# Transformer layer with causal rotary attention and a LoRA feed-forward

A Trainium2 kernel in Tile, and a series of changes to it. Each change is traced through the code, then its result is given.

Every large matrix product is done as seven half-size products (`PRODUCTS`) on TensorE, summed in up to four PSUM accumulators that ScalarE and VectorE drain. In the first phase a loop over 32 units of 21 ticks interleaves the next unit's q, k and v slabs with the current unit's two head pairs: scores, exponentials, transposes, values, and a store to `attn` in DRAM. In each tick `run` emits the `"pe"` entries, then the filler product, then the remaining events. The second phase loops over 16 slabs, doing output projection, two normalizations, feed-forward with LoRA and bias, and the final normalization with residual. Pools are stacked from the left and right ends of SBUF, and semaphores derived from the tile accesses order the engines and DMAs.

## The inputs

The reference program's inputs, by name, type and shape:

~~~text
L0_attn_hidden_states: float32 [8, 512, 1024]
L0_attn_Wq: float32 [1024, 1024]
L0_attn_Wk: float32 [1024, 1024]
L0_attn_Wv: float32 [1024, 1024]
L0_attn_Wo: float32 [1024, 1024]
L0_ffn_weight: float32 [1024, 1024]
L0_ffn_bias: float32 [1024]
L0_ffn_lora_A: float32 [3, 16, 1024]
L0_ffn_lora_B: float32 [3, 1024, 16]
L0_ffn_lora_start_indices: int32 [4]
~~~

## The kernel

This version passes the check below.

~~~python
from collections import defaultdict
from contextlib import ExitStack
import concourse.bass as bass
import concourse.tile as tile
from concourse import mybir
from concourse.bass import ts
from concourse.masks import make_identity
from concourse._compat import with_exitstack
F32 = mybir.dt.float32
I32 = mybir.dt.int32
AF = mybir.ActivationFunctionType
ALU = mybir.AluOpType
PSUM = bass.MemoryType.PSUM
DRAM = bass.MemoryType.DRAM
P = 128
B, S, E = 8, 512, 1024
HEADS, HD = 16, 64
NT = S // P
NK = E // P
NH = NK // 2
HT = S // 2
NQUAD = HEADS // 4
HALF = 512
NLORA, RANK = 3, 16
NR = NLORA * RANK
EPS = 1e-5
MASK_VAL = -1e9
ALL = slice(None)
PRODUCTS = [
    ("L11", "R11", "a"),
    ("S2", "T2", "b"),
    ("S1", "T1", "c"),
    ("S3", "T3", "b"),
    ("L12", "R21", "a"),
    ("L22", "T4", "d"),
    ("S4", "R22", "c"),
]
NP = len(PRODUCTS)
class Product:
    def __init__(self, nc, pool, tmp, shape, name, mm, dest, extra=None):
        self.nc, self.pool, self.tmp, self.shape, self.name = nc, pool, tmp, shape, name
        self.mm, self.dest, self.extra = mm, dest, extra or {}
        self.acc, self.t = {}, {}
    def product(self, n):
        left, right, a = PRODUCTS[n]
        first = a not in self.acc
        if first:
            self.acc[a] = self.pool.tile(self.shape, F32, tag="acc", name=f"acc{a}_{self.name}")
        self.mm(self.acc[a], left, right, first, self.extra.get(n))
    def _tmp(self, n):
        self.t[n] = self.tmp.tile(self.shape, F32, tag=n, name=f"{n}_{self.name}")
        return self.t[n]
    def drain(self, n):
        nc, t, acc = self.nc, self.t, self.acc
        add = lambda out, x, a: nc.vector.tensor_tensor(out, acc[a], x, op=ALU.add)
        if n == 1:
            nc.scalar.copy(self._tmp("p1"), acc["a"])
        elif n == 2:
            add(self._tmp("u2"), t["p1"], "b")
        elif n == 4:
            add(self._tmp("u3"), t["p1"], "b")
            add(self.dest(1, 1), t["u3"], "c")
        elif n == 5:
            nc.scalar.copy(self.dest(0, 0), acc["a"])
        elif n == 6:
            add(self.dest(1, 0), t["u3"], "d")
        elif n == 7:
            add(self.dest(0, 1), t["u2"], "c")
@with_exitstack
def sandwich_kernel(
    ctx: ExitStack,
    tc: tile.TileContext,
    x: bass.AP,
    wq: bass.AP,
    wk: bass.AP,
    wv: bass.AP,
    wo: bass.AP,
    wf: bass.AP,
    lora_a: bass.AP,
    lora_b: bass.AP,
    bias: bass.AP,
    starts: bass.AP,
    rope: bass.AP,
    lora_idx: bass.AP,
    out: bass.AP,
):
    nc = tc.nc
    ctx.enter_context(tc.manual_schedule())
    const = ctx.enter_context(tc.tile_pool(name="const", bufs=1))
    dram = ctx.enter_context(tc.tile_pool(name="dram", bufs=1, space=DRAM))
    ident = const.tile([P, P], F32, name="ident")
    make_identity(nc, ident)
    eps = const.tile([P, 1], F32, name="eps")
    nc.gpsimd.memset(eps, EPS)
    eps_sd = const.tile([P, 1], F32, name="eps_sd")
    def moments(pool, src, mv, name):
        st = pool.tile([P, 2, 6], F32, tag="bnst", name=f"bnst_{name}")
        for g in range(2):
            nc.vector.bn_stats(st[:, g, :], src[:, ts(g, HALF)])
        nc.vector.bn_aggr(mv, st)
    def rstd_of(pool, var, n, name):
        sd = pool.tile([P, n], F32, tag="sd", name=f"sd_{name}")
        nc.scalar.activation(sd, var, AF.Sqrt, bias=eps, scale=1.0)
        rs = pool.tile([P, n], F32, tag="rstd", name=f"rstd_{name}")
        nc.vector.reciprocal(rs, sd)
        return rs
    def normed(dst, src, mean, rs):
        nc.vector.tensor_scalar(dst, src, mean, rs, op0=ALU.subtract, op1=ALU.mult)
    def left_sums(L, s1, s2, s4):
        L11, L12, L21, L22 = (L[f"L{n}"] for n in ("11", "12", "21", "22"))
        L.update(S1=s1, S2=s2, S3=L21, S4=s4)
        return [
            lambda eng, k=ALL: eng.tensor_tensor(s1[:, k], L21[:, k], L22[:, k], op=ALU.add),
            lambda eng, k=ALL: eng.tensor_tensor(s2[:, k], s1[:, k], L11[:, k], op=ALU.subtract),
            lambda eng, k=ALL: eng.tensor_tensor(L21[:, k], L11[:, k], L21[:, k], op=ALU.subtract),
            lambda eng, k=ALL: eng.tensor_tensor(s4[:, k], L12[:, k], s2[:, k], op=ALU.subtract),
        ]
    def right_sums(eng, R, t1, t2, t3, t4):
        eng.tensor_tensor(t1, R["R12"], R["R11"], op=ALU.subtract)
        eng.tensor_tensor(t2, R["R22"], t1, op=ALU.subtract)
        eng.tensor_tensor(t3, R["R22"], R["R12"], op=ALU.subtract)
        eng.tensor_tensor(t4, R["R21"], t2, op=ALU.subtract)
        R.update(T1=t1, T2=t2, T3=t3, T4=t4)
    attn = [dram.tile([P, NK, S], F32, name=f"attn_{b}") for b in range(B)]
    phase_a = ExitStack()
    streams = ExitStack()
    qkvp = phase_a.enter_context(tc.tile_pool(name="qkv", bufs=2))
    work = phase_a.enter_context(tc.tile_pool(name="work", bufs=2))
    small = phase_a.enter_context(tc.tile_pool(name="small", bufs=4))
    ac = phase_a.enter_context(tc.tile_pool(name="ac", bufs=1))
    ps_p = phase_a.enter_context(tc.tile_pool(name="ps_p", bufs=3, space=PSUM))
    ps_s = phase_a.enter_context(tc.tile_pool(name="ps_s", bufs=1, space=PSUM))
    ps_t = phase_a.enter_context(tc.tile_pool(name="ps_t", bufs=2, space=PSUM))
    ps_v = phase_a.enter_context(tc.tile_pool(name="ps_v", bufs=1, space=PSUM))
    xp = streams.enter_context(tc.tile_pool(name="xp", bufs=4, side="right"))
    xtp = streams.enter_context(tc.tile_pool(name="xtp", bufs=2, side="right"))
    wp = streams.enter_context(tc.tile_pool(name="wp", bufs=2, side="right"))
    pw = streams.enter_context(tc.tile_pool(name="pw", bufs=2, side="right"))
    xs, rs_x, mv_x = {}, {}, {}
    def load_x(b, t):
        xs[b, t] = xp.tile([P, E], F32, tag="x", name=f"x_{b}_{t}")
        nc.sync.dma_start(out=xs[b, t], in_=x[b, ts(t, P), :])
    def stats_x(b, t):
        if t % 2 == 0:
            mv_x[b, t // 2] = small.tile([P, 2, 2], F32, tag="mv", name=f"mv_{b}_{t}")
        moments(small, xs[b, t], mv_x[b, t // 2][:, t % 2, :], f"{b}_{t}")
    def rstd_x(b, h):
        rs_x[b, h] = rstd_of(small, mv_x[b, h][:, :, 1], 2, f"x{b}_{h}")
    def norm_x(b, t):
        h, c = divmod(t, 2)
        normed(xs[b, t], xs[b, t], mv_x[b, h][:, c, 0:1], rs_x[b, h][:, c : c + 1])
    xr = {}
    def open_xt(b):
        xr[b] = {
            n: xtp.tile([P, NH, HT], F32, tag=n, name=f"{n}_{b}")
            for n in ("R11", "R12", "R21", "R22", "T1", "T2", "T4")
        }
    def transpose_x(b, t, g):
        pt = ps_t.tile([P, NH, P], F32, tag="tp", name=f"ptx_{b}_{t}_{g}")
        for k in range(NH):
            nc.tensor.transpose(pt[:, k, :], xs[b, t][:, ts(NH * g + k, P)], ident)
        return pt
    def keep_xt(b, t, g, pt):
        j, c = divmod(t, 2)
        nc.scalar.copy(xr[b][f"R{g + 1}{j + 1}"][:, :, ts(c, P)], pt)
    def sums_x(b, eng):
        R = xr[b]
        right_sums(eng, R, R["T1"], R["T2"], R["R12"], R["T4"])
    def prepare_x(b):
        ev = defaultdict(list)
        for t in range(NT):
            ev[t].append(lambda t=t: load_x(b, t))
        ev[8].append(lambda: open_xt(b))
        for t in range(NT):
            ev[6 + 2 * t + (t // 2) * 6].append(lambda t=t: stats_x(b, t))
        for h in range(2):
            ev[10 + 10 * h].append(lambda h=h: rstd_x(b, h))
            for c in range(2):
                ev[12 + 10 * h + c].append(lambda h=h, c=c: norm_x(b, 2 * h + c))
        at = [20, 22, 23, 30, 32, 33, 41, 43]
        for n in range(8):
            t, g = divmod(n, 2)
            ev[at[n]].append(("pe", lambda t=t, g=g: transpose_x(b, t, g)))
            ev[at[n]].append(("post", lambda pt, t=t, g=g: keep_xt(b, t, g, pt)))
        ev[46].append(lambda: sums_x(b, nc.gpsimd))
        return ev
    cos = ac.tile([P, S], F32, name="cos")
    sin = ac.tile([P, S], F32, name="sin")
    mask = ac.tile([P, S], F32, name="mask")
    w_in = {"q": wq, "k": wk, "v": wv}
    ws = {}
    def slab_of(n):
        u, w = divmod(n, 3)
        return u, "qkv"[w]
    N_SLABS = 3 * B * NQUAD
    def load_w(n):
        if n >= N_SLABS:
            return
        u, w = slab_of(n)
        raw = wp.tile([P, 2, 2, NH, P], F32, tag="raw", bufs=3, name=f"w{w}_{u}")
        nc.sync.dma_start(out=raw, in_=w_in[w][u % NQUAD])
        ws[n] = {f"L{i + 1}{j + 1}": raw[:, i, j] for i in range(2) for j in range(2)}
    def sums_w(n, eng):
        if n >= N_SLABS:
            return
        u, w = slab_of(n)
        c = wp.tile([P, 3, NH, P], F32, tag="sums", name=f"s{w}_{u}")
        for op in left_sums(ws[n], c[:, 0], c[:, 1], c[:, 2]):
            op(eng)
    heads = {}
    def open_heads(u):
        heads[u] = {
            "q": qkvp.tile([P, 2, S], F32, tag="q", name=f"q_{u}"),
            "k": qkvp.tile([P, 2, S], F32, tag="k", name=f"k_{u}"),
            "v": qkvp.tile([P, NT, 2 * P], F32, tag="v", name=f"v_{u}"),
        }
    def slab(n):
        u, w = slab_of(n)
        R, L = xr[u // NQUAD], ws[n]
        name = f"{w}{u}"
        if w == "v":
            def mm(acc, left, right, first, _):
                for c in range(2):
                    for k in range(NH):
                        nc.tensor.matmul(
                            acc[:, ts(c, P)],
                            lhsT=R[right][:, k, ts(c, P)],
                            rhs=L[left][:, k, :],
                            start=(first and c == 0 and k == 0),
                            stop=True,
                            skip_group_check=True,
                        )
            def dest(i, j):
                return heads[u]["v"][:, 2 * j : 2 * j + 2, ts(i, P)]
            return Product(nc, ps_p, pw, [P, HT], name, mm, dest), None
        eo = [pw.tile([P, S], F32, tag="eo"[i] + "w", name=f"{'eo'[i]}{name}") for i in range(2)]
        def mm(acc, left, right, first, _):
            for k in range(NH):
                nc.tensor.matmul(
                    acc,
                    lhsT=L[left][:, k, :],
                    rhs=R[right][:, k, :],
                    start=(first and k == 0),
                    stop=True,
                    skip_group_check=True,
                )
        return Product(nc, ps_p, pw, [P, HT], name, mm, lambda i, j: eo[i][:, ts(j, HT)]), eo
    def rotate(n, eo, step, m):
        u, w = slab_of(n)
        e, o = eo
        if step == 0:
            for i in range(4):
                m[i] = pw.tile([P, S], F32, tag=f"m{i}", bufs=1, name=f"m{i}{w}_{u}")
            nc.vector.tensor_tensor(m[0], e, cos, op=ALU.mult)
            nc.vector.tensor_tensor(m[1], o, sin, op=ALU.mult)
            nc.gpsimd.tensor_tensor(m[0], m[0], m[1], op=ALU.add)
        elif step == 1:
            nc.vector.tensor_tensor(m[2], o, cos, op=ALU.mult)
            nc.vector.tensor_tensor(m[3], e, sin, op=ALU.mult)
            nc.gpsimd.tensor_tensor(m[2], m[2], m[3], op=ALU.add)
        else:
            for c in range(2):
                for h in range(4):
                    r = (h % 2) * HD + c * 32
                    nc.sync.dma_start(
                        out=heads[u][w][r : r + 32, h // 2, :],
                        in_=m[2 * c][h * 32 : (h + 1) * 32, :],
                    )
    class Pair:
        def __init__(self, u, i):
            self.u, self.i = u, i
            self.name = f"{u}_{i}"
            self.pr, self.sm, self.ps = {}, {}, {}
        def scores(self, qbs):
            qT, kT = heads[self.u]["q"], heads[self.u]["k"]
            ps = ps_s.tile([P, 2, S], F32, tag="s", name=f"s_{self.name}_{qbs[0]}")
            at = 0
            for qb in qbs:
                L = (qb + 1) * P
                for j in range(2):
                    r = slice(j * HD, (j + 1) * HD)
                    nc.tensor.matmul(
                        ps[:, j, at : at + L],
                        lhsT=qT[r, self.i, ts(qb, P)],
                        rhs=kT[r, self.i, :L],
                        start=True,
                        stop=True,
                    )
                self.ps[qb] = ps[:, :, at : at + L]
                at += L
        def exps(self, qbs):
            pr = work.tile([P, 2, S], F32, tag="pr", bufs=4, name=f"pr_{self.name}_{qbs[0]}")
            at = 0
            for qb in qbs:
                L = (qb + 1) * P
                v = self.pr[qb] = pr[:, :, at : at + L]
                at += L
                nm = small.tile([P, 2], F32, tag="nm", name=f"nm_{self.name}_{qb}")
                sm = self.sm[qb] = small.tile([P, 2], F32, tag="sm", name=f"sm_{self.name}_{qb}")
                for j in range(2):
                    nc.vector.tensor_tensor_reduce(
                        out=v[:, j, :],
                        in0=self.ps[qb][:, j, :],
                        in1=mask[:, S - L :],
                        scale=-1.0 / HD**0.5,
                        scalar=3.0e38,
                        op0=ALU.add,
                        op1=ALU.min,
                        accum_out=nm[:, j : j + 1],
                    )
                    nc.scalar.activation(
                        v[:, j, :], v[:, j, :], AF.Exp,
                        bias=nm[:, j : j + 1], scale=-1.0, accum_out=sm[:, j : j + 1],
                    )
        def scale(self, qbs):
            for qb in qbs:
                rs = small.tile([P, 2], F32, tag="rs", name=f"rs_{self.name}_{qb}")
                nc.vector.reciprocal(rs, self.sm[qb])
                for j in range(2):
                    v = self.pr[qb][:, j, :]
                    nc.scalar.mul(v, v, rs[:, j : j + 1])
        def transpose(self, qbs):
            if qbs[0] == 0:
                self.pT = [
                    work.tile([P, NT, S], F32, tag="pT", name=f"pT_{self.name}_{j}")
                    for j in range(2)
                ]
            self.pt = []
            for j in range(2):
                pt = ps_t.tile([P, NT, P], F32, tag="tp", name=f"ptp_{self.name}_{qbs[0]}_{j}")
                n = 0
                for qb in qbs:
                    for kb in range(qb + 1):
                        nc.tensor.transpose(pt[:, n, :], self.pr[qb][:, j, ts(kb, P)], ident)
                        n += 1
                self.pt.append(pt)
        def keep(self, qbs):
            for j in range(2):
                copy = nc.scalar.copy if j == 0 else nc.vector.tensor_copy
                if qbs[0] == 0:
                    copy(self.pT[j][:, 0, 0 : 2 * P], self.pt[j][:, 0:2, :])
                    copy(self.pT[j][:, 1, P : 2 * P], self.pt[j][:, 2, :])
                else:
                    (qb,) = qbs
                    copy(self.pT[j][:, : qb + 1, ts(qb, P)], self.pt[j][:, : qb + 1, :])
        def values(self):
            v = heads[self.u]["v"]
            self.po = po = ps_v.tile([P, S], F32, tag="v", name=f"po_{self.name}")
            for kb in range(NT):
                for j in range(2):
                    c = (2 * self.i + j) * HD
                    nc.tensor.matmul(
                        po[j * HD : (j + 1) * HD, kb * P :],
                        lhsT=v[:, kb, c : c + HD],
                        rhs=self.pT[j][:, kb, kb * P :],
                        start=(kb == 0),
                        stop=(kb == NT - 1),
                    )
        def store(self):
            b, quad = divmod(self.u, NQUAD)
            ao = work.tile([P, S], F32, tag="ao", name=f"ao_{self.name}")
            nc.vector.tensor_copy(ao, self.po)
            nc.sync.dma_start(out=attn[b][:, 2 * quad + self.i, :], in_=ao)
        def events(self):
            A, B2, C = (0, 1), (2,), (3,)
            return {
                0: [("pe", lambda: self.scores(A)), ("post", lambda _: self.exps(A))],
                2: [("pe", lambda: self.scores(B2)), ("post", lambda _: self.exps(B2))],
                3: [lambda: self.scale(A)],
                4: [
                    ("pe", lambda: self.transpose(A)), ("post", lambda _: self.keep(A)),
                    ("pe", lambda: self.scores(C)), ("post", lambda _: self.exps(C)),
                ],
                5: [lambda: self.scale(B2)],
                6: [("pe", lambda: self.transpose(B2)), ("post", lambda _: self.keep(B2))],
                7: [lambda: self.scale(C)],
                8: [("pe", lambda: self.transpose(C)), ("post", lambda _: self.keep(C))],
                10 + self.i: [("pe", self.values), ("post", lambda _: self.store())],
            }
    U = B * NQUAD
    events = defaultdict(list)
    PER = 3 * NP
    def run(tick, filler):
        evs = events.pop(tick, [])
        got = []
        for e in evs:
            if isinstance(e, tuple) and e[0] == "pe":
                got.append(e[1]())
        if filler:
            filler()
        got = iter(got)
        for e in evs:
            if not isinstance(e, tuple):
                e()
            elif e[0] == "post":
                e[1](next(got))
    def add(at, evs):
        for k, v in evs.items():
            events[at + k] += v
    pending = []
    def unit_filler(u, base):
        fill = {}
        for w in range(3):
            n = 3 * u + w
            cell = {}
            def go(p, n=n, w=w, cell=cell):
                if p == 0:
                    if w == 0:
                        open_heads(u)
                    cell["s"], cell["eo"] = slab(n)
                    load_w(n + 2)
                cell["s"].product(p)
                if p == 0:
                    while pending:
                        pending.pop()()
                if p:
                    cell["s"].drain(p)
                if p == 1:
                    sums_w(n + 1, nc.gpsimd)
                if p == NP - 1:
                    pending.append(lambda: cell["s"].drain(NP))
                    if cell["eo"] is not None:
                        m = {}
                        for k in range(3):
                            events[base + w * NP + NP + 1 + k].append(
                                lambda k=k: rotate(n, cell["eo"], k, m)
                            )
            for p in range(NP):
                fill[w * NP + p] = lambda p=p, go=go: go(p)
        return fill
    nc.scalar.activation(eps_sd, eps, AF.Sqrt)
    for t in range(NT):
        load_x(0, t)
        if t == 1:
            load_w(0)
    load_w(1)
    nc.sync.dma_start(out=cos, in_=rope[0])
    nc.sync.dma_start(out=sin, in_=rope[1])
    nc.gpsimd.memset(mask, 0.0)
    nc.gpsimd.affine_select(
        out=mask[:, S - P :], in_=mask[:, S - P :], compare_op=ALU.is_ge, fill=MASK_VAL,
        base=0, pattern=[[-1, P]], channel_multiplier=1,
    )
    sums_w(0, nc.gpsimd)
    open_xt(0)
    first = {}
    for t in range(NT + 1):
        if t < NT:
            mv = small.tile([P, 2], F32, tag="mv0", name=f"mv0_{t}")
            moments(small, xs[0, t], mv, f"0_{t}")
            first[t] = mv, rstd_of(small, mv[:, 1:2], 1, f"x0_{t}")
        if t:
            mv, rs = first[t - 1]
            normed(xs[0, t - 1], xs[0, t - 1], mv[:, 0:1], rs)
            for g in range(2):
                keep_xt(0, t - 1, g, transpose_x(0, t - 1, g))
    sums_x(0, nc.vector)
    fill = unit_filler(0, -PER)
    for k in range(PER):
        run(k - PER, fill[k])
    NS = 2 * B
    aT = {}
    def blocks(s):
        b, t = divmod(s, 2)
        return b, (t, t + 2)
    def load_slab(s):
        b, tt = blocks(s)
        aT[s] = ap.tile([P, NK, 2, P], F32, tag="aT", bufs=2, name=f"aT_{s}")
        for j in range(2):
            nc.sync.dma_start(out=aT[s][:, :, j, :], in_=attn[b][:, :, ts(tt[j], P)])
    def sums(pool, t, tag, name, eng):
        R = {f"R{g + 1}{j + 1}": t[:, ts(g, NH), j, :] for g in range(2) for j in range(2)}
        c = pool.tile([P, 4, NH, P], F32, tag=tag, name=f"{tag}_{name}")
        right_sums(eng, R, c[:, 0], c[:, 1], c[:, 2], c[:, 3])
        return R
    for u in range(U):
        base = u * PER
        b, quad = divmod(u, NQUAD)
        add(base, Pair(u, 0).events())
        add(base + 10, Pair(u, 1).events())
        if quad == 0 and b + 1 < B:
            add(base, prepare_x(b + 1))
        if u + 1 < U:
            fill = unit_filler(u + 1, base)
            for k in range(PER):
                run(base + k, fill[k])
        else:
            while pending:
                pending.pop()()
            streams.close()
            wop = tc.alloc_tile_pool(name="wo", bufs=1, side="right")
            ap = tc.alloc_tile_pool(name="ap", bufs=1, side="right")
            def load_halves(pool, src, name):
                W = {}
                for n in ("L11", "L21", "L22", "L12"):
                    W[n] = pool.tile([P, NH, HALF], F32, name=f"{name}_{n}")
                    nc.sync.dma_start(out=W[n], in_=src[int(n[1]) - 1, int(n[2]) - 1])
                s = [pool.tile([P, NH, HALF], F32, name=f"{name}_{n}") for n in ("S1", "S2", "S4")]
                return W, left_sums(W, *s)
            Wo, wo_sums = load_halves(wop, wo, "wo")
            load_slab(0)
            wfp = tc.alloc_tile_pool(name="wf", bufs=1, side="right")
            Wf, wf_sums = load_halves(wfp, wf, "wf")
            aR = {0: sums(ap, aT[0], "aS", 0, nc.gpsimd)}
            for op in wo_sums:
                op(nc.gpsimd)
            for k in range(PER + 1):
                run(base + k, None)
    assert not events, sorted(events)
    phase_a.close()
    with ExitStack() as a:
        lc = a.enter_context(tc.tile_pool(name="lc", bufs=1))
        big = a.enter_context(tc.tile_pool(name="big", bufs=1))
        rows = a.enter_context(tc.tile_pool(name="rows", bufs=2))
        small = a.enter_context(tc.tile_pool(name="small2", bufs=6))
        tmp = a.enter_context(tc.tile_pool(name="tmp2", bufs=1))
        ps_p = a.enter_context(tc.tile_pool(name="ps_p2", bufs=4, space=PSUM))
        ps_t = a.enter_context(tc.tile_pool(name="ps_t2", bufs=2, space=PSUM))
        ps_h = a.enter_context(tc.tile_pool(name="ps_h", bufs=1, space=PSUM))
        xin, xT, o = {}, {}, {}
        def load_xin(s):
            b, tt = blocks(s)
            for j in range(2):
                xin[s, j] = rows.tile([P, E], F32, tag="xr", name=f"xr_{s}_{j}")
                nc.sync.dma_start(out=xin[s, j], in_=x[b, ts(tt[j], P), :])
        load_xin(0)
        la_sb = lc.tile([P, NK, HD], F32, name="la_sb")
        nc.gpsimd.memset(la_sb, 0.0)
        nc.sync.dma_start(out=la_sb[:, :, 0:NR], in_=lora_a.rearrange("(k p) r -> p k r", p=P))
        lb_sb = lc.tile([P, E], F32, name="lb_sb")
        nc.gpsimd.memset(lb_sb, 0.0)
        nc.sync.dma_start(out=lb_sb[0:NR, :], in_=lora_b)
        nc.sync.dma_start(out=lb_sb[HD : HD + NR, :], in_=lora_b)
        nc.sync.dma_start(out=lb_sb[NR : NR + 1, :], in_=bias)
        lbd = lc.tile([P, HALF], F32, name="lbd")
        nc.gpsimd.tensor_tensor(lbd, lb_sb[:, 0:HALF], lb_sb[:, HALF:E], op=ALU.subtract)
        idx_sb = lc.tile([P, B + 2], F32, name="idx_sb")
        nc.sync.dma_start(out=idx_sb, in_=lora_idx)
        st_i = lc.tile([P, 4], I32, name="st_i")
        nc.sync.dma_start(out=st_i, in_=starts.to_broadcast([P, 4]))
        st_f = lc.tile([P, 4], F32, name="st_f")
        nc.vector.tensor_copy(st_f, st_i)
        le = lc.tile([P, 4, B], F32, name="le")
        for n in range(4):
            nc.vector.tensor_scalar(
                le[:, n, :], idx_sb[:, 2:], st_f[:, n : n + 1], None, op0=ALU.is_ge
            )
        sel = lc.tile([P, B], F32, name="sel")
        low = lc.tile([P, B], F32, name="low")
        nc.vector.tensor_scalar(low, le[:, 0, :], -1.0, 2.0, op0=ALU.mult, op1=ALU.add)
        nc.vector.tensor_tensor(low, low, le[:, 1, :], op=ALU.mult)
        nc.vector.tensor_tensor(low, low, le[:, 0, :], op=ALU.add)
        nc.vector.tensor_scalar(sel, le[:, 3, :], 3.0, None, op0=ALU.add)
        nc.vector.tensor_tensor(sel, sel, low, op=ALU.subtract)
        nc.vector.tensor_tensor(sel, sel, le[:, 2, :], op=ALU.mult)
        nc.vector.tensor_tensor(sel, sel, low, op=ALU.add)
        nc.vector.tensor_scalar(sel, sel, idx_sb[:, 0:1], None, op0=ALU.is_equal)
        hts = {}
        def attn_out(s):
            o[s] = [rows.tile([P, E], F32, tag="o", bufs=4, name=f"o_{s}_{j}") for j in range(2)]
            def mm(acc, left, right, first, _):
                for k in range(NH):
                    nc.tensor.matmul(
                        acc, lhsT=aR[s][right][:, k, :], rhs=Wo[left][:, k, :],
                        start=(first and k == 0), stop=True, skip_group_check=True,
                    )
            dest = lambda i, j: o[s][j][:, ts(i, HALF)]
            return Product(nc, ps_p, tmp, [P, HALF], f"o{s}", mm, dest)
        ys = {}
        def feed_forward(s):
            ys[s] = [rows.tile([P, E], F32, tag="y", name=f"y_{s}_{j}") for j in range(2)]
            R, ht = xT[s], hts[s]
            lora = {
                2: (1, lb_sb[:, HALF:E]), 4: (0, lb_sb[:, 0:HALF]),
                5: (0, lb_sb[:, HALF:E]), 6: (1, lbd),
            }
            def mm(acc, left, right, first, extra):
                for k in range(NH):
                    nc.tensor.matmul(
                        acc, lhsT=R[right][:, k, :], rhs=Wf[left][:, k, :],
                        start=(first and k == 0), stop=True, skip_group_check=True,
                    )
                if extra:
                    j, rhs = extra
                    nc.tensor.matmul(
                        acc, lhsT=ht[:, ts(j, P)], rhs=rhs,
                        start=False, stop=True, skip_group_check=True,
                    )
            dest = lambda i, j: ys[s][j][:, ts(i, HALF)]
            return Product(nc, ps_p, tmp, [P, HALF], f"f{s}", mm, dest, lora)
        st = {}
        def stats(key, src, h, j, mv):
            if (key, j) not in st:
                st[key, j] = small.tile([P, 2, 6], F32, tag="bnst", name=f"bn_{key}_{j}")
            nc.vector.bn_stats(st[key, j][:, h, :], src[:, ts(h, HALF)])
        def rstd(key):
            mv = small.tile([P, 2, 2], F32, tag="mv", name=f"mv_{key}")
            for j in range(2):
                nc.vector.bn_aggr(mv[:, j, :], st.pop((key, j)))
            return mv, rstd_of(small, mv[:, :, 1], 2, key)
        xn = {}
        def ln_o(s):
            for j in range(2):
                for h in range(2):
                    stats(f"o{s}", o[s][j], h, j, None)
            mv, rs = rstd(f"o{s}")
            for j in range(2):
                normed(o[s][j], o[s][j], mv[:, j, 0:1], rs[:, j : j + 1])
                nc.gpsimd.tensor_tensor(o[s][j], o[s][j], xin[s, j], op=ALU.add)
        def ln_x(s):
            for j in range(2):
                for h in range(2):
                    stats(f"x{s}", o[s][j], h, j, None)
            mv, rs = rstd(f"x{s}")
            for j in range(2):
                xn[s, j] = rows.tile([P, E], F32, tag="xn", name=f"xn_{s}_{j}")
                normed(xn[s, j], o[s][j], mv[:, j, 0:1], rs[:, j : j + 1])
        x1t = {}
        def transpose_x1(s, j, g):
            if (s not in x1t):
                x1t[s] = big.tile([P, NK, 2, P], F32, tag="xT", name=f"xT_{s}")
            pt = ps_t.tile([P, NH, P], F32, tag="tp", name=f"ptf_{s}_{j}_{g}")
            for k in range(NH):
                nc.tensor.transpose(pt[:, k, :], xn[s, j][:, ts(NH * g + k, P)], ident)
            return pt
        def keep_x1(s, j, g, pt):
            nc.scalar.copy(x1t[s][:, ts(g, NH), j, :], pt)
        def lora_in(s):
            ph = ps_h.tile([P, 2 * P], F32, tag="h", name=f"ph_{s}")
            for k in range(NK):
                r = (k % 2) * HD
                nc.tensor.matmul(
                    ph[r : r + HD, :], lhsT=la_sb[:, k, :], rhs=x1t[s][:, k, :, :],
                    start=(k < 2), stop=(k >= NK - 2),
                )
            return ph
        def lora_keep(s, ph):
            b = s // 2
            hts[s] = lc.tile([P, 2 * P], F32, tag="ht", bufs=2, name=f"ht_{s}")
            nc.vector.tensor_scalar(
                hts[s], ph, sel[:, b : b + 1], idx_sb[:, 1:2], op0=ALU.mult, op1=ALU.add
            )
        def finish(s, j):
            b, tt = blocks(s)
            y = ys[s][j]
            mv = small.tile([P, 2], F32, tag="mvy", name=f"mvy_{s}_{j}")
            moments(small, y, mv, f"y{s}_{j}")
            rs = rstd_of(small, mv[:, 1:2], 1, f"y{s}_{j}")
            last = s == NS - 1 and j == 1
            for h in range(2 if last else 1):
                c = ts(h, HALF) if last else slice(0, E)
                normed(y[:, c], y[:, c], mv[:, 0:1], rs)
                eng = nc.vector if h else nc.gpsimd
                eng.tensor_tensor(y[:, c], y[:, c], o[s][j][:, c], op=ALU.add)
                nc.sync.dma_start(out=out[b, ts(tt[j], P), c], in_=y[:, c])
        for n, op in enumerate(wf_sums):
            for k in range(NH):
                events[2 + (NH * n + k) * 11 // 16].append(lambda op=op, k=k: op(nc.vector, k))
        order = [("o", 0)]
        for s in range(NS):
            if s + 1 < NS:
                order.append(("o", s + 1))
            order.append(("f", s))
        pending = []
        for g, (kind, s) in enumerate(order):
            base = g * NP
            if kind == "o":
                events[base + NP].append(lambda s=s: ln_o(s))
                events[base + NP + 2].append(lambda s=s: ln_x(s))
                at = base + NP + 4 if s == 0 else base + 2 * NP + (0 if s + 1 < NS else 0)
                for n in range(4):
                    j, gg = divmod(n, 2)
                    events[at + n // 2].append(("pe", lambda s=s, j=j, gg=gg: transpose_x1(s, j, gg)))
                    events[at + n // 2].append(("post", lambda pt, s=s, j=j, gg=gg: keep_x1(s, j, gg, pt)))
                events[at + 2].append(("pe", lambda s=s: lora_in(s)))
                events[at + 2].append(("post", lambda ph, s=s: lora_keep(s, ph)))
                events[at + 2].append(
                    lambda s=s: xT.__setitem__(s, sums(big, x1t[s], "xS", s, nc.gpsimd))
                )
                if s + 1 < NS:
                    events[base].append(lambda s=s: load_slab(s + 1))
                    events[base + 3].append(lambda s=s: load_xin(s + 1) if s == 0 else None)
                    if s:
                        events[base + NP + 3].append(lambda s=s: load_xin(s + 1))
                    nxt = base + NP + (0 if s == 0 else 3)
                    events[nxt - 1].append(
                        lambda s=s: aR.__setitem__(s + 1, sums(ap, aT[s + 1], "aS", s + 1, nc.gpsimd))
                    )
            else:
                events[base + NP - 1].append(lambda s=s: finish(s, 0))
                events[base + NP].append(lambda s=s: finish(s, 1))
        for g, (kind, s) in enumerate(order):
            base = g * NP
            cell = {}
            for p in range(NP):
                def fill(p=p):
                    if p == 0:
                        cell["p"] = attn_out(s) if kind == "o" else feed_forward(s)
                    cell["p"].product(p)
                    if p == 0:
                        while pending:
                            pending.pop()()
                    else:
                        cell["p"].drain(p)
                    if p == NP - 1:
                        c = cell["p"]
                        pending.append(lambda: c.drain(NP))
                if kind == "f" and s == NS - 1 and p == 0:
                    while pending:
                        pending.pop()()
                    for k in sorted(k for k in events if k < base + 3):
                        run(k, None)
                run(base + p, fill)
        while pending:
            pending.pop()()
        for k in sorted(events):
            run(k, None)
    wfp.release()
    ap.release()
    wop.release()
_OUTS = [((B, S, E), "float32")]
def _shape_constants():
    import numpy as np
    inv_freq = np.float32(1.0) / np.power(
        np.float32(10000.0), np.arange(0, HD, 2, dtype=np.float32) / np.float32(HD)
    )
    ang = np.arange(S, dtype=np.float32)[:, None] * inv_freq[None, :]
    rope = np.stack([np.tile(np.cos(ang).T, (4, 1)), np.tile(np.sin(ang).T, (4, 1))])
    idx = np.zeros((P, B + 2), np.float32)
    idx[:, 0] = -1
    for r in (0, HD):
        idx[r : r + NR, 0] = np.arange(NR) // RANK + 2
    idx[NR, 1] = 1
    idx[:, 2:] = np.arange(B)[None, :]
    return rope.astype(np.float32), idx
def kernel(
    L0_attn_hidden_states,
    L0_attn_Wq,
    L0_attn_Wk,
    L0_attn_Wv,
    L0_attn_Wo,
    L0_ffn_weight,
    L0_ffn_bias,
    L0_ffn_lora_A,
    L0_ffn_lora_B,
    L0_ffn_lora_start_indices,
):
    import numpy as np
    import concourse.bacc as bacc
    from concourse.bass_utils import run_bass_kernel_spmd
    def by_quads(w):
        w = np.asarray(w).reshape(2, NH, P, NQUAD, 2, P)
        return w.transpose(3, 2, 4, 0, 1, 5)
    def even_odd(w):
        w = np.asarray(w).reshape(E, NQUAD, 4, HD // 2, 2)
        return w.transpose(0, 1, 4, 2, 3).reshape(E, E)
    def by_halves(w):
        return np.asarray(w).reshape(2, NH, P, 2, HALF).transpose(3, 0, 2, 1, 4)
    rope, idx = _shape_constants()
    given = {
        "x": L0_attn_hidden_states,
        "wq": by_quads(even_odd(L0_attn_Wq)),
        "wk": by_quads(even_odd(L0_attn_Wk)),
        "wv": by_quads(L0_attn_Wv),
        "wo": by_halves(L0_attn_Wo),
        "wf": by_halves(np.asarray(L0_ffn_weight).T),
        "lora_a": np.asarray(L0_ffn_lora_A).reshape(NR, E).T,
        "lora_b": np.asarray(L0_ffn_lora_B).transpose(0, 2, 1).reshape(NR, E),
        "bias": np.asarray(L0_ffn_bias).reshape(1, E),
        "starts": np.asarray(L0_ffn_lora_start_indices).reshape(1, 4),
        "rope": rope,
        "lora_idx": idx,
    }
    nc = bacc.Bacc("TRN2", target_bir_lowering=False, num_devices=1, dynamic_dma_scratch_size=1024)
    arrays, args = {}, []
    for name, a in given.items():
        a = np.ascontiguousarray(a)
        arrays[f"in_{name}_dram"] = a
        args.append(
            nc.dram_tensor(
                f"in_{name}_dram", a.shape, mybir.dt.from_np(a.dtype), kind="ExternalInput"
            ).ap()
        )
    for i, (shape, dtype) in enumerate(_OUTS):
        args.append(
            nc.dram_tensor(
                f"out_{i}_dram", shape, mybir.dt.from_np(np.dtype(dtype)), kind="ExternalOutput"
            ).ap()
        )
    with tile.TileContext(nc) as tc:
        sandwich_kernel(tc, *args)
    r = run_bass_kernel_spmd(nc, [arrays], core_ids=[0])
    return r.results[0]["out_0_dram"]
~~~

## The check

Each version is built for the chip and then run in the instruction-level simulator with its race detector on. The run must end, and the outputs must be finite and agree with the reference within bounds. A version can fail by a data race (a PSUM bank conflict among them), a semaphore race, a deadlock, NaN or inf, wrong values, a read of memory that it has not written, or a refusal by the build. The simulator fills memory that was never written with NaN and refuses most reads of bytes that still belong to an earlier tile. Tile gives a tile its slot at its first write; tiles of one tag take their slots in the order in which the code first writes them, while other ready work may be reordered; a deadlock over slots is found when the kernel is built.

## Change 1, to the kernel above

~~~diff
--- before.py
+++ after.py
@@ -250,7 +250,7 @@
         e, o = eo
         if step == 0:
             for i in range(4):
-                m[i] = pw.tile([P, S], F32, tag=f"m{i}", bufs=1, name=f"m{i}{w}_{u}")
+                m[i] = work.tile([P, S], F32, tag=f"m{i}", bufs=1, name=f"m{i}{w}_{u}")
             nc.vector.tensor_tensor(m[0], e, cos, op=ALU.mult)
             nc.vector.tensor_tensor(m[1], o, sin, op=ALU.mult)
             nc.gpsimd.tensor_tensor(m[0], m[0], m[1], op=ALU.add)
~~~

The change allocates the four rotary temporaries `m0` to `m3` from `work`, on the left side within `phase_a`, instead of from `pw`. Two things are to be checked: whether `work` with these tiles fits in SBUF beside `wop`, `ap` and `wfp` while `phase_a` is still open, and whether each single `m{i}` slot is rewritten only after the previous `rotate` and its DMAs have read it.

Per partition the left side holds `qkv` (three tags, two slots of 4 KiB each, 24 KiB), `ac` (6), `const` and `small` (under 2 together) and `work`: `pr` 16, `pT` 16, `ao` 4 and now `m0` to `m3` 8, so 44. That is under 76 KiB. While `streams` is open, `pw` shrinks by the same 8 KiB. In the last unit `streams.close()` comes first, then `wop` (56), `ap` (24) and `wfp` (56) take 136. The sum stays under 212 of the 224 KiB the Trainium skill ("SBUF — State Buffer") gives, and `dynamic_dma_scratch_size=1024` takes 1 KiB. It fits.

`rotate` runs at ticks 8 to 10 for q, 15 to 17 for k, and 29 for the next q, so every access to one set of `m` tiles is emitted before the next set's first write. `m[1]` and `m[3]` are last read by the `nc.gpsimd` adds, `m[0]` and `m[2]` by four DMAs each. A slot passes on only after all accessors complete, DMAs included. Those DMAs wait for the adds and for the `heads` slot of two units earlier, whose scores were emitted before, so each wait ends.

Verdict: it passes the check.

Result: the version passed the check.

## Change 2, on top of change 1

~~~diff
--- before.py
+++ after.py
@@ -131,11 +131,9 @@
     ps_p = phase_a.enter_context(tc.tile_pool(name="ps_p", bufs=3, space=PSUM))
     ps_s = phase_a.enter_context(tc.tile_pool(name="ps_s", bufs=1, space=PSUM))
     ps_t = phase_a.enter_context(tc.tile_pool(name="ps_t", bufs=2, space=PSUM))
-    ps_v = phase_a.enter_context(tc.tile_pool(name="ps_v", bufs=1, space=PSUM))
     xp = streams.enter_context(tc.tile_pool(name="xp", bufs=4, side="right"))
     xtp = streams.enter_context(tc.tile_pool(name="xtp", bufs=2, side="right"))
     wp = streams.enter_context(tc.tile_pool(name="wp", bufs=2, side="right"))
-    pw = streams.enter_context(tc.tile_pool(name="pw", bufs=2, side="right"))
     xs, rs_x, mv_x = {}, {}, {}
     def load_x(b, t):
         xs[b, t] = xp.tile([P, E], F32, tag="x", name=f"x_{b}_{t}")
@@ -232,8 +230,8 @@
                         )
             def dest(i, j):
                 return heads[u]["v"][:, 2 * j : 2 * j + 2, ts(i, P)]
-            return Product(nc, ps_p, pw, [P, HT], name, mm, dest), None
-        eo = [pw.tile([P, S], F32, tag="eo"[i] + "w", name=f"{'eo'[i]}{name}") for i in range(2)]
+            return Product(nc, ps_p, work, [P, HT], name, mm, dest), None
+        eo = [work.tile([P, S], F32, tag="eo"[i] + "w", name=f"{'eo'[i]}{name}") for i in range(2)]
         def mm(acc, left, right, first, _):
             for k in range(NH):
                 nc.tensor.matmul(
@@ -244,7 +242,7 @@
                     stop=True,
                     skip_group_check=True,
                 )
-        return Product(nc, ps_p, pw, [P, HT], name, mm, lambda i, j: eo[i][:, ts(j, HT)]), eo
+        return Product(nc, ps_p, work, [P, HT], name, mm, lambda i, j: eo[i][:, ts(j, HT)]), eo
     def rotate(n, eo, step, m):
         u, w = slab_of(n)
         e, o = eo
@@ -271,23 +269,20 @@
             self.u, self.i = u, i
             self.name = f"{u}_{i}"
             self.pr, self.sm, self.ps = {}, {}, {}
-        def scores(self, qbs):
+        def scores(self, order):
             qT, kT = heads[self.u]["q"], heads[self.u]["k"]
-            ps = ps_s.tile([P, 2, S], F32, tag="s", name=f"s_{self.name}_{qbs[0]}")
-            at = 0
-            for qb in qbs:
+            ps = ps_s.tile([P, 3, S], F32, tag="s", name=f"s_{self.name}_{order[0][0]}")
+            for qb, j, bank, at in order:
                 L = (qb + 1) * P
-                for j in range(2):
-                    r = slice(j * HD, (j + 1) * HD)
-                    nc.tensor.matmul(
-                        ps[:, j, at : at + L],
-                        lhsT=qT[r, self.i, ts(qb, P)],
-                        rhs=kT[r, self.i, :L],
-                        start=True,
-                        stop=True,
-                    )
-                self.ps[qb] = ps[:, :, at : at + L]
-                at += L
+                r = slice(j * HD, (j + 1) * HD)
+                self.ps[qb, j] = ps[:, bank, at : at + L]
+                nc.tensor.matmul(
+                    self.ps[qb, j],
+                    lhsT=qT[r, self.i, ts(qb, P)],
+                    rhs=kT[r, self.i, :L],
+                    start=True,
+                    stop=True,
+                )
         def exps(self, qbs):
             pr = work.tile([P, 2, S], F32, tag="pr", bufs=4, name=f"pr_{self.name}_{qbs[0]}")
             at = 0
@@ -297,10 +292,10 @@
                 at += L
                 nm = small.tile([P, 2], F32, tag="nm", name=f"nm_{self.name}_{qb}")
                 sm = self.sm[qb] = small.tile([P, 2], F32, tag="sm", name=f"sm_{self.name}_{qb}")
-                for j in range(2):
+                for j in (1, 0):
                     nc.vector.tensor_tensor_reduce(
                         out=v[:, j, :],
-                        in0=self.ps[qb][:, j, :],
+                        in0=self.ps[qb, j],
                         in1=mask[:, S - L :],
                         scale=-1.0 / HD**0.5,
                         scalar=3.0e38,
@@ -345,7 +340,7 @@
                     copy(self.pT[j][:, : qb + 1, ts(qb, P)], self.pt[j][:, : qb + 1, :])
         def values(self):
             v = heads[self.u]["v"]
-            self.po = po = ps_v.tile([P, S], F32, tag="v", name=f"po_{self.name}")
+            self.po = po = ps_t.tile([P, S], F32, tag="tp", name=f"po_{self.name}")
             for kb in range(NT):
                 for j in range(2):
                     c = (2 * self.i + j) * HD
@@ -363,13 +358,18 @@
             nc.sync.dma_start(out=attn[b][:, 2 * quad + self.i, :], in_=ao)
         def events(self):
             A, B2, C = (0, 1), (2,), (3,)
+            three = [(1, 0, 2, 0), (2, 1, 1, 0), (2, 0, 0, 0), (0, 1, 1, 3 * P), (0, 0, 0, 3 * P),
+                     (1, 1, 2, 2 * P)]
             return {
-                0: [("pe", lambda: self.scores(A)), ("post", lambda _: self.exps(A))],
-                2: [("pe", lambda: self.scores(B2)), ("post", lambda _: self.exps(B2))],
+                0: [
+                    ("pe", lambda: self.scores(three)),
+                    ("post", lambda _: [self.exps(A), self.exps(B2)]),
+                ],
                 3: [lambda: self.scale(A)],
                 4: [
                     ("pe", lambda: self.transpose(A)), ("post", lambda _: self.keep(A)),
-                    ("pe", lambda: self.scores(C)), ("post", lambda _: self.exps(C)),
+                    ("pe", lambda: self.scores([(3, 0, 0, 0), (3, 1, 1, 0)])),
+                    ("post", lambda _: self.exps(C)),
                 ],
                 5: [lambda: self.scale(B2)],
                 6: [("pe", lambda: self.transpose(B2)), ("post", lambda _: self.keep(B2))],
~~~

The change moves the `pw` tiles into `work`, drops `ps_v`, puts `po` under tag `tp` of `ps_t`, and computes three query blocks' scores into one three-bank tile. Two things are to be checked: whether each `tp` slot is released before `po` or a transpose needs it, and whether the enlarged `work` fits in SBUF beside `wop`, `ap` and `wfp` during the last unit.

Modulo `PER` = 21, `transpose` takes two `tp` tiles at ticks 4, 6, 8, 14, 16 and 18, `transpose_x` one at 20, 1, 2, 9, 11 and 12, and `po` one at 10 and 0. Each is copied out by the same tick's `"post"` entry. No tick needs a third slot, so the two suffice.

`work` now holds `pr` 16 KiB, `pT` 16, `ao` 4, `m0` to `m3` 8, `p1`, `u2`, `u3` 6, and `ew`, `ow` 8: 58 KiB. With `qkv` 24 and `ac` 6 the left side has 88, still open because `phase_a.close()` follows the last unit. On the right, `wop` takes seven 8 KiB tiles, 56, and `ap` 16 + 8 = 24. `wfp` asks for another 56. 88 + 80 + 56 = 224 KiB is the whole partition, before `const`, `small` and the descriptor scratch, so pool `wf` cannot be placed.

A second fault lies in `three`: `(1, 0, 2, 0)` and `(1, 1, 2, 2 * P)` write bank 2 from different row tiles with no wait between. That needs a run; pools are placed at build.

Verdict: the build refuses it.

Result: the version was refused by the build.

~~~text
ValueError: Not enough space for pool "wf" with 56 kb per partition, max_allocated=0 in MemoryType.SB. There was 53.15625 kb per partition left
  Pool allocated at kernel.py:502
  line 791, in kernel: sandwich_kernel(tc, *args)
~~~

## Change 3, to the kernel above

~~~diff
--- before.py
+++ after.py
@@ -455,6 +455,27 @@
             for g in range(2):
                 keep_xt(0, t - 1, g, transpose_x(0, t - 1, g))
     sums_x(0, nc.vector)
+    idx_sb = const.tile([P, B + 2], F32, name="idx_sb")
+    nc.sync.dma_start(out=idx_sb, in_=lora_idx)
+    st_i = ac.tile([P, 4], I32, name="st_i")
+    nc.sync.dma_start(out=st_i, in_=starts.to_broadcast([P, 4]))
+    st_f = ac.tile([P, 4], F32, name="st_f")
+    nc.vector.tensor_copy(st_f, st_i)
+    le = ac.tile([P, 4, B], F32, name="le")
+    for n in range(4):
+        nc.vector.tensor_scalar(
+            le[:, n, :], idx_sb[:, 2:], st_f[:, n : n + 1], None, op0=ALU.is_ge
+        )
+    sel = const.tile([P, B], F32, name="sel")
+    low = ac.tile([P, B], F32, name="low")
+    nc.vector.tensor_scalar(low, le[:, 0, :], -1.0, 2.0, op0=ALU.mult, op1=ALU.add)
+    nc.vector.tensor_tensor(low, low, le[:, 1, :], op=ALU.mult)
+    nc.vector.tensor_tensor(low, low, le[:, 0, :], op=ALU.add)
+    nc.vector.tensor_scalar(sel, le[:, 3, :], 3.0, None, op0=ALU.add)
+    nc.vector.tensor_tensor(sel, sel, low, op=ALU.subtract)
+    nc.vector.tensor_tensor(sel, sel, le[:, 2, :], op=ALU.mult)
+    nc.vector.tensor_tensor(sel, sel, low, op=ALU.add)
+    nc.vector.tensor_scalar(sel, sel, idx_sb[:, 0:1], None, op0=ALU.is_equal)
     fill = unit_filler(0, -PER)
     for k in range(PER):
         run(k - PER, fill[k])
@@ -509,6 +530,7 @@
     assert not events, sorted(events)
     phase_a.close()
     with ExitStack() as a:
+        wfp = a.enter_context(tc.tile_pool(name="wf", bufs=1))
         lc = a.enter_context(tc.tile_pool(name="lc", bufs=1))
         big = a.enter_context(tc.tile_pool(name="big", bufs=1))
         rows = a.enter_context(tc.tile_pool(name="rows", bufs=2))
@@ -534,27 +556,6 @@
         nc.sync.dma_start(out=lb_sb[NR : NR + 1, :], in_=bias)
         lbd = lc.tile([P, HALF], F32, name="lbd")
         nc.gpsimd.tensor_tensor(lbd, lb_sb[:, 0:HALF], lb_sb[:, HALF:E], op=ALU.subtract)
-        idx_sb = lc.tile([P, B + 2], F32, name="idx_sb")
-        nc.sync.dma_start(out=idx_sb, in_=lora_idx)
-        st_i = lc.tile([P, 4], I32, name="st_i")
-        nc.sync.dma_start(out=st_i, in_=starts.to_broadcast([P, 4]))
-        st_f = lc.tile([P, 4], F32, name="st_f")
-        nc.vector.tensor_copy(st_f, st_i)
-        le = lc.tile([P, 4, B], F32, name="le")
-        for n in range(4):
-            nc.vector.tensor_scalar(
-                le[:, n, :], idx_sb[:, 2:], st_f[:, n : n + 1], None, op0=ALU.is_ge
-            )
-        sel = lc.tile([P, B], F32, name="sel")
-        low = lc.tile([P, B], F32, name="low")
-        nc.vector.tensor_scalar(low, le[:, 0, :], -1.0, 2.0, op0=ALU.mult, op1=ALU.add)
-        nc.vector.tensor_tensor(low, low, le[:, 1, :], op=ALU.mult)
-        nc.vector.tensor_tensor(low, low, le[:, 0, :], op=ALU.add)
-        nc.vector.tensor_scalar(sel, le[:, 3, :], 3.0, None, op0=ALU.add)
-        nc.vector.tensor_tensor(sel, sel, low, op=ALU.subtract)
-        nc.vector.tensor_tensor(sel, sel, le[:, 2, :], op=ALU.mult)
-        nc.vector.tensor_tensor(sel, sel, low, op=ALU.add)
-        nc.vector.tensor_scalar(sel, sel, idx_sb[:, 0:1], None, op0=ALU.is_equal)
         hts = {}
         def attn_out(s):
             o[s] = [rows.tile([P, E], F32, tag="o", bufs=4, name=f"o_{s}_{j}") for j in range(2)]
~~~

The change loads `idx_sb` and computes `sel` before the first unit, in `const` with temporaries in `ac`, and opens a pool bound to `wfp` in the second phase. Two things are to be checked: whether `idx_sb` and `sel` stay live and unchanged until `lora_keep` reads them, and whether every pool bound to `wfp` is released exactly once and in stack order with `ap` and `wop`.

`idx_sb` and `sel` are allocated once each in `const`, which has one slot per tag, no other tile of those names, and stays open until `ctx` exits. `idx_sb` is written by one DMA. `sel` is last written by the `is_equal` line, after which only `lora_keep` reads it. `st_i`, `st_f`, `le` and `low` sit in `ac`, and all their readers stand in the same block, long before `phase_a.close()`. Both operands reach `lora_keep` intact.

The name `wfp` is bound twice. The last unit still runs `wfp = tc.alloc_tile_pool(name="wf", bufs=1, side="right")` and loads `Wf` into that pool. After `phase_a.close()` the new line `wfp = a.enter_context(tc.tile_pool(name="wf", bufs=1))` rebinds the name to a second, empty pool.

Leaving `with ExitStack() as a:` closes that second pool. The next line, `wfp.release()`, reaches the same object and releases it again, which the build refuses. The right-side pool is released by no line, so it would still lie above `ap` at `ap.release()`; that line comes after `wfp.release()` and is never reached.

Verdict: the build refuses it.

Result: the version was refused by the build.

~~~text
AssertionError: Pool already released
  line 792, in kernel: sandwich_kernel(tc, *args)
  line 719, in sandwich_kernel: wfp.release()
~~~

## Change 4, on top of change 1

~~~diff
--- before.py
+++ after.py
@@ -25,7 +25,6 @@
 NR = NLORA * RANK
 EPS = 1e-5
 MASK_VAL = -1e9
-ALL = slice(None)
 PRODUCTS = [
     ("L11", "R11", "a"),
     ("S2", "T2", "b"),
@@ -110,10 +109,10 @@
         L11, L12, L21, L22 = (L[f"L{n}"] for n in ("11", "12", "21", "22"))
         L.update(S1=s1, S2=s2, S3=L21, S4=s4)
         return [
-            lambda eng, k=ALL: eng.tensor_tensor(s1[:, k], L21[:, k], L22[:, k], op=ALU.add),
-            lambda eng, k=ALL: eng.tensor_tensor(s2[:, k], s1[:, k], L11[:, k], op=ALU.subtract),
-            lambda eng, k=ALL: eng.tensor_tensor(L21[:, k], L11[:, k], L21[:, k], op=ALU.subtract),
-            lambda eng, k=ALL: eng.tensor_tensor(s4[:, k], L12[:, k], s2[:, k], op=ALU.subtract),
+            lambda eng: eng.tensor_tensor(s1, L21, L22, op=ALU.add),
+            lambda eng: eng.tensor_tensor(s2, s1, L11, op=ALU.subtract),
+            lambda eng: eng.tensor_tensor(L21, L11, L21, op=ALU.subtract),
+            lambda eng: eng.tensor_tensor(s4, L12, s2, op=ALU.subtract),
         ]
     def right_sums(eng, R, t1, t2, t3, t4):
         eng.tensor_tensor(t1, R["R12"], R["R11"], op=ALU.subtract)
@@ -135,7 +134,6 @@
     xp = streams.enter_context(tc.tile_pool(name="xp", bufs=4, side="right"))
     xtp = streams.enter_context(tc.tile_pool(name="xtp", bufs=2, side="right"))
     wp = streams.enter_context(tc.tile_pool(name="wp", bufs=2, side="right"))
-    pw = streams.enter_context(tc.tile_pool(name="pw", bufs=2, side="right"))
     xs, rs_x, mv_x = {}, {}, {}
     def load_x(b, t):
         xs[b, t] = xp.tile([P, E], F32, tag="x", name=f"x_{b}_{t}")
@@ -177,7 +175,7 @@
             ev[10 + 10 * h].append(lambda h=h: rstd_x(b, h))
             for c in range(2):
                 ev[12 + 10 * h + c].append(lambda h=h, c=c: norm_x(b, 2 * h + c))
-        at = [20, 22, 23, 30, 32, 33, 41, 43]
+        at = [21, 22, 23, 30, 31, 32, 42, 43]
         for n in range(8):
             t, g = divmod(n, 2)
             ev[at[n]].append(("pe", lambda t=t, g=g: transpose_x(b, t, g)))
@@ -232,8 +230,8 @@
                         )
             def dest(i, j):
                 return heads[u]["v"][:, 2 * j : 2 * j + 2, ts(i, P)]
-            return Product(nc, ps_p, pw, [P, HT], name, mm, dest), None
-        eo = [pw.tile([P, S], F32, tag="eo"[i] + "w", name=f"{'eo'[i]}{name}") for i in range(2)]
+            return Product(nc, ps_p, work, [P, HT], name, mm, dest), None
+        eo = [work.tile([P, S], F32, tag="eo"[i] + "w", name=f"{'eo'[i]}{name}") for i in range(2)]
         def mm(acc, left, right, first, _):
             for k in range(NH):
                 nc.tensor.matmul(
@@ -244,7 +242,7 @@
                     stop=True,
                     skip_group_check=True,
                 )
-        return Product(nc, ps_p, pw, [P, HT], name, mm, lambda i, j: eo[i][:, ts(j, HT)]), eo
+        return Product(nc, ps_p, work, [P, HT], name, mm, lambda i, j: eo[i][:, ts(j, HT)]), eo
     def rotate(n, eo, step, m):
         u, w = slab_of(n)
         e, o = eo
@@ -499,8 +497,6 @@
                 return W, left_sums(W, *s)
             Wo, wo_sums = load_halves(wop, wo, "wo")
             load_slab(0)
-            wfp = tc.alloc_tile_pool(name="wf", bufs=1, side="right")
-            Wf, wf_sums = load_halves(wfp, wf, "wf")
             aR = {0: sums(ap, aT[0], "aS", 0, nc.gpsimd)}
             for op in wo_sums:
                 op(nc.gpsimd)
@@ -509,6 +505,7 @@
     assert not events, sorted(events)
     phase_a.close()
     with ExitStack() as a:
+        wfp = a.enter_context(tc.tile_pool(name="wf", bufs=1))
         lc = a.enter_context(tc.tile_pool(name="lc", bufs=1))
         big = a.enter_context(tc.tile_pool(name="big", bufs=1))
         rows = a.enter_context(tc.tile_pool(name="rows", bufs=2))
@@ -523,6 +520,7 @@
             for j in range(2):
                 xin[s, j] = rows.tile([P, E], F32, tag="xr", name=f"xr_{s}_{j}")
                 nc.sync.dma_start(out=xin[s, j], in_=x[b, ts(tt[j], P), :])
+        Wf, wf_sums = load_halves(wfp, wf, "wf")
         load_xin(0)
         la_sb = lc.tile([P, NK, HD], F32, name="la_sb")
         nc.gpsimd.memset(la_sb, 0.0)
@@ -654,8 +652,7 @@
                 eng.tensor_tensor(y[:, c], y[:, c], o[s][j][:, c], op=ALU.add)
                 nc.sync.dma_start(out=out[b, ts(tt[j], P), c], in_=y[:, c])
         for n, op in enumerate(wf_sums):
-            for k in range(NH):
-                events[2 + (NH * n + k) * 11 // 16].append(lambda op=op, k=k: op(nc.vector, k))
+            events[4 + n].append(lambda op=op: op(nc.vector))
         order = [("o", 0)]
         for s in range(NS):
             if s + 1 < NS:
@@ -715,7 +712,6 @@
             pending.pop()()
         for k in sorted(events):
             run(k, None)
-    wfp.release()
     ap.release()
     wop.release()
 _OUTS = [((B, S, E), "float32")]
~~~

The change moves the `pw` tiles into `work`, loads `Wf` after `phase_a` closes into a left-side pool, runs `wf_sums` whole, and shifts some `transpose_x` ticks. Two things are to be checked: whether the `Wf` loads and sums are ordered after `phase_a`'s last accesses and before `feed_forward` reads them, and whether each shifted transpose follows its `norm_x` and finds a free `tp` slot.

`load_halves(wfp, wf, "wf")` stands after `phase_a.close()`, and its left-side pool covers bytes of `qkv` and `work`. Their last accesses, unit 31's `values` and `store`, are emitted by tick 21 of that unit, and the loads wait for the old tiles' accessors. The sums run at ticks 4 to 7 in list order on `nc.vector`; `s1` reads `L21` before it is overwritten. `feed_forward(0)` is third in `order` and starts at tick 2 × 7 = 14, so it reads finished sums. Space holds: `work` at 58 KiB makes the left side under 90, beside 108 on the right with `streams` open and 80 after. The second phase totals 210 KiB. `a` closes `wfp` once, then `ap` and `wop` follow.

`norm_x` runs at ticks 12, 13, 22 and 23 for blocks 0 to 3. Their transposes now run at 21 and 22, 23 and 30, 31 and 32, 42 and 43, and `sums_x` follows at 46. Modulo 21 these fall on 0, 1, 2, 9, 10 and 11, while `transpose` takes `tp` at 4, 6, 8, 14, 16 and 18. `po` has `ps_v`, so a slot is free each time.

Verdict: it passes the check.

Result: the version passed the check.

## Change 5, to the kernel above

~~~diff
--- before.py
+++ after.py
@@ -271,23 +271,20 @@
             self.u, self.i = u, i
             self.name = f"{u}_{i}"
             self.pr, self.sm, self.ps = {}, {}, {}
-        def scores(self, qbs):
+        def scores(self, order):
             qT, kT = heads[self.u]["q"], heads[self.u]["k"]
-            ps = ps_s.tile([P, 2, S], F32, tag="s", name=f"s_{self.name}_{qbs[0]}")
-            at = 0
-            for qb in qbs:
+            ps = ps_s.tile([P, 3, S], F32, tag="s", name=f"s_{self.name}_{order[0][0]}")
+            for qb, j, bank, at in order:
                 L = (qb + 1) * P
-                for j in range(2):
-                    r = slice(j * HD, (j + 1) * HD)
-                    nc.tensor.matmul(
-                        ps[:, j, at : at + L],
-                        lhsT=qT[r, self.i, ts(qb, P)],
-                        rhs=kT[r, self.i, :L],
-                        start=True,
-                        stop=True,
-                    )
-                self.ps[qb] = ps[:, :, at : at + L]
-                at += L
+                r = slice(j * HD, (j + 1) * HD)
+                self.ps[qb, j] = ps[:, bank, at : at + L]
+                nc.tensor.matmul(
+                    self.ps[qb, j],
+                    lhsT=qT[r, self.i, ts(qb, P)],
+                    rhs=kT[r, self.i, :L],
+                    start=True,
+                    stop=True,
+                )
         def exps(self, qbs):
             pr = work.tile([P, 2, S], F32, tag="pr", bufs=4, name=f"pr_{self.name}_{qbs[0]}")
             at = 0
@@ -297,10 +294,10 @@
                 at += L
                 nm = small.tile([P, 2], F32, tag="nm", name=f"nm_{self.name}_{qb}")
                 sm = self.sm[qb] = small.tile([P, 2], F32, tag="sm", name=f"sm_{self.name}_{qb}")
-                for j in range(2):
+                for j in (1, 0):
                     nc.vector.tensor_tensor_reduce(
                         out=v[:, j, :],
-                        in0=self.ps[qb][:, j, :],
+                        in0=self.ps[qb, j],
                         in1=mask[:, S - L :],
                         scale=-1.0 / HD**0.5,
                         scalar=3.0e38,
@@ -345,7 +342,7 @@
                     copy(self.pT[j][:, : qb + 1, ts(qb, P)], self.pt[j][:, : qb + 1, :])
         def values(self):
             v = heads[self.u]["v"]
-            self.po = po = ps_v.tile([P, S], F32, tag="v", name=f"po_{self.name}")
+            self.po = po = ps_t.tile([P, S], F32, tag="tp", name=f"po_{self.name}")
             for kb in range(NT):
                 for j in range(2):
                     c = (2 * self.i + j) * HD
@@ -363,13 +360,18 @@
             nc.sync.dma_start(out=attn[b][:, 2 * quad + self.i, :], in_=ao)
         def events(self):
             A, B2, C = (0, 1), (2,), (3,)
+            three = [(1, 0, 2, 0), (2, 1, 1, 0), (2, 0, 0, 0), (0, 1, 1, 3 * P), (0, 0, 0, 3 * P),
+                     (1, 1, 2, 2 * P)]
             return {
-                0: [("pe", lambda: self.scores(A)), ("post", lambda _: self.exps(A))],
-                2: [("pe", lambda: self.scores(B2)), ("post", lambda _: self.exps(B2))],
+                0: [
+                    ("pe", lambda: self.scores(three)),
+                    ("post", lambda _: [self.exps(A), self.exps(B2)]),
+                ],
                 3: [lambda: self.scale(A)],
                 4: [
                     ("pe", lambda: self.transpose(A)), ("post", lambda _: self.keep(A)),
-                    ("pe", lambda: self.scores(C)), ("post", lambda _: self.exps(C)),
+                    ("pe", lambda: self.scores([(3, 0, 0, 0), (3, 1, 1, 0)])),
+                    ("post", lambda _: self.exps(C)),
                 ],
                 5: [lambda: self.scale(B2)],
                 6: [("pe", lambda: self.transpose(B2)), ("post", lambda _: self.keep(B2))],
~~~

The change computes the scores of query blocks 0 to 2 into one three-bank `ps_s` tile and takes `po` from `ps_t` under tag `tp`. Two things are to be checked: whether the regions listed in `three` stay disjoint, each within one bank, until `exps` reads them, and whether the PSUM pools fit in eight banks with `po` and the transposes sharing two `tp` slots.

In `three`, banks 0 and 1 each get columns 0 to 383 and 384 to 511, and bank 2 gets 0 to 255 and 256 to 511. The columns are disjoint, and both `exps` calls are emitted before block 3's scores take the only `ps_s` slot. But bank 0 holds only j = 0 and bank 1 only j = 1, while bank 2 holds both: `(1, 0, 2, 0)`, the first matmul, and `(1, 1, 2, 2 * P)`, the sixth.

`r = slice(j * HD, (j + 1) * HD)` puts their operands on partitions 0 to 63 and 64 to 127, two row tiles that the array runs concurrently. Both write all 128 partitions of bank 2. The Trainium skill ("PSUM — Partial Sum Buffer") says different row tiles may not access one bank at the same time and leaves the synchronization to software. All six matmuls come from one TensorE loop; the four between touch other banks and carry no wait on the first. Issue order alone separates the two writes, which is a race.

The PSUM count is sound: `ps_p` 3, `ps_s` 3, `ps_t` 2, and `ps_v` has no tile. `po` takes `tp` at ticks 10 and 0, where no transpose does.

Verdict: it fails with a data race.

Result: the version failed with a data race.

~~~text
PsumBankConflict: PSUM bank conflict (core 0): PE WRITE(s_0_0_1_457) and the earlier PE WRITE(s_0_0_1_457) both use PSUM bank 5, partitions 0-31, and nothing orders them: the earlier instruction is PE instruction #145 and engine PE is only synchronized with PE instructions through #120. PSUM collision: two Tensor Engine matmuls from different row tiles (stationary operands at SBUF partitions 0 and 64, tiling mode 64x128) write the same PSUM bank quadrant (partitions 0-127 and 0-127) without ordering. The PE array runs different row tiles of one tiling mode concurrently; on trn2 this is NRT error 1004 (PSUM_COLLISION) at 4 or more fp32 columns per matmul and silently wrong sums at 1-2 columns. Order the two with a semaphore wait, or put them on different banks. (neuron-cc's scheduler fences such pairs, in a pass concourse does not run; Tile serializes the accesses to each PSUM bank.)
[cut]
~~~

## Change 6, on top of change 1

~~~diff
--- before.py
+++ after.py
@@ -135,7 +135,6 @@
     xp = streams.enter_context(tc.tile_pool(name="xp", bufs=4, side="right"))
     xtp = streams.enter_context(tc.tile_pool(name="xtp", bufs=2, side="right"))
     wp = streams.enter_context(tc.tile_pool(name="wp", bufs=2, side="right"))
-    pw = streams.enter_context(tc.tile_pool(name="pw", bufs=2, side="right"))
     xs, rs_x, mv_x = {}, {}, {}
     def load_x(b, t):
         xs[b, t] = xp.tile([P, E], F32, tag="x", name=f"x_{b}_{t}")
@@ -232,8 +231,8 @@
                         )
             def dest(i, j):
                 return heads[u]["v"][:, 2 * j : 2 * j + 2, ts(i, P)]
-            return Product(nc, ps_p, pw, [P, HT], name, mm, dest), None
-        eo = [pw.tile([P, S], F32, tag="eo"[i] + "w", name=f"{'eo'[i]}{name}") for i in range(2)]
+            return Product(nc, ps_p, work, [P, HT], name, mm, dest), None
+        eo = [work.tile([P, S], F32, tag="eo"[i] + "w", name=f"{'eo'[i]}{name}") for i in range(2)]
         def mm(acc, left, right, first, _):
             for k in range(NH):
                 nc.tensor.matmul(
@@ -244,7 +243,7 @@
                     stop=True,
                     skip_group_check=True,
                 )
-        return Product(nc, ps_p, pw, [P, HT], name, mm, lambda i, j: eo[i][:, ts(j, HT)]), eo
+        return Product(nc, ps_p, work, [P, HT], name, mm, lambda i, j: eo[i][:, ts(j, HT)]), eo
     def rotate(n, eo, step, m):
         u, w = slab_of(n)
         e, o = eo
@@ -271,23 +270,20 @@
             self.u, self.i = u, i
             self.name = f"{u}_{i}"
             self.pr, self.sm, self.ps = {}, {}, {}
-        def scores(self, qbs):
+        def scores(self, order):
             qT, kT = heads[self.u]["q"], heads[self.u]["k"]
-            ps = ps_s.tile([P, 2, S], F32, tag="s", name=f"s_{self.name}_{qbs[0]}")
-            at = 0
-            for qb in qbs:
+            ps = ps_s.tile([P, 3, S], F32, tag="s", name=f"s_{self.name}_{order[0][0]}")
+            for qb, j, bank, at in order:
                 L = (qb + 1) * P
-                for j in range(2):
-                    r = slice(j * HD, (j + 1) * HD)
-                    nc.tensor.matmul(
-                        ps[:, j, at : at + L],
-                        lhsT=qT[r, self.i, ts(qb, P)],
-                        rhs=kT[r, self.i, :L],
-                        start=True,
-                        stop=True,
-                    )
-                self.ps[qb] = ps[:, :, at : at + L]
-                at += L
+                r = slice(j * HD, (j + 1) * HD)
+                self.ps[qb, j] = ps[:, bank, at : at + L]
+                nc.tensor.matmul(
+                    self.ps[qb, j],
+                    lhsT=qT[r, self.i, ts(qb, P)],
+                    rhs=kT[r, self.i, :L],
+                    start=True,
+                    stop=True,
+                )
         def exps(self, qbs):
             pr = work.tile([P, 2, S], F32, tag="pr", bufs=4, name=f"pr_{self.name}_{qbs[0]}")
             at = 0
@@ -297,10 +293,10 @@
                 at += L
                 nm = small.tile([P, 2], F32, tag="nm", name=f"nm_{self.name}_{qb}")
                 sm = self.sm[qb] = small.tile([P, 2], F32, tag="sm", name=f"sm_{self.name}_{qb}")
-                for j in range(2):
+                for j in (1, 0):
                     nc.vector.tensor_tensor_reduce(
                         out=v[:, j, :],
-                        in0=self.ps[qb][:, j, :],
+                        in0=self.ps[qb, j],
                         in1=mask[:, S - L :],
                         scale=-1.0 / HD**0.5,
                         scalar=3.0e38,
@@ -345,7 +341,7 @@
                     copy(self.pT[j][:, : qb + 1, ts(qb, P)], self.pt[j][:, : qb + 1, :])
         def values(self):
             v = heads[self.u]["v"]
-            self.po = po = ps_v.tile([P, S], F32, tag="v", name=f"po_{self.name}")
+            self.po = po = ps_t.tile([P, S], F32, tag="tp", name=f"po_{self.name}")
             for kb in range(NT):
                 for j in range(2):
                     c = (2 * self.i + j) * HD
@@ -363,13 +359,18 @@
             nc.sync.dma_start(out=attn[b][:, 2 * quad + self.i, :], in_=ao)
         def events(self):
             A, B2, C = (0, 1), (2,), (3,)
+            three = [(1, 0, 2, 0), (2, 1, 1, 0), (2, 0, 0, 0), (0, 1, 1, 3 * P), (0, 0, 0, 3 * P),
+                     (1, 1, 2, 2 * P)]
             return {
-                0: [("pe", lambda: self.scores(A)), ("post", lambda _: self.exps(A))],
-                2: [("pe", lambda: self.scores(B2)), ("post", lambda _: self.exps(B2))],
+                0: [
+                    ("pe", lambda: self.scores(three)),
+                    ("post", lambda _: [self.exps(A), self.exps(B2)]),
+                ],
                 3: [lambda: self.scale(A)],
                 4: [
                     ("pe", lambda: self.transpose(A)), ("post", lambda _: self.keep(A)),
-                    ("pe", lambda: self.scores(C)), ("post", lambda _: self.exps(C)),
+                    ("pe", lambda: self.scores([(3, 0, 0, 0), (3, 1, 1, 0)])),
+                    ("post", lambda _: self.exps(C)),
                 ],
                 5: [lambda: self.scale(B2)],
                 6: [("pe", lambda: self.transpose(B2)), ("post", lambda _: self.keep(B2))],
~~~

The change moves the `pw` tiles into `work`, packs three query blocks' scores into one three-bank tile, and takes `po` from `ps_t`, leaving `ps_v` declared. Two things are to be checked: whether `phase_a`'s pools, including the larger `work`, fit in SBUF together with `wop`, `ap` and `wfp`, and whether the PSUM pools fit in eight banks with `po` sharing the `tp` slots.

`work` already holds `pr` 4 × 4 KiB, `pT` 2 × 8, `ao` 2 × 2 and `m0` to `m3` 4 × 2, which is 44 KiB. The diff adds `p1`, `u2` and `u3` at 2 × 1 KiB each and `ew` and `ow` at 2 × 2 each, so 58. `qkv` is 24 and `ac` 6, giving 88 KiB on the left, and `phase_a.close()` comes only after the last unit.

In that unit `streams.close()` empties the right side. `wop` takes seven tiles of 8 KiB, 56; `ap` takes two of `aT` and one of `aS`, 24. That leaves less than 224 - 168 = 56 KiB, since `const`, `small` and the descriptor scratch also need room. `wfp` needs exactly seven tiles of 8 KiB, 56, so pool `wf` cannot be placed.

In PSUM, `acc` takes three banks, the `s` tile three and `tp` two; no line takes a tile from `ps_v`, so eight suffice. `three` also sends row tiles j = 0 and j = 1 into bank 2 with no wait between them. That race could show only in a run, and the build stops at the pool.

Verdict: the build refuses it.

Result: the version was refused by the build.

~~~text
ValueError: Not enough space for pool "wf" with 56 kb per partition, max_allocated=0 in MemoryType.SB. There was 53.15625 kb per partition left
  Pool allocated at kernel.py:503
  line 792, in kernel: sandwich_kernel(tc, *args)
~~~
